# A change to a kernel

A Trainium2 kernel in raw Bass. Each change is traced through the code before it is run; then its result is given, and at the end why.

## The inputs

From the reference program:

~~~python
kernel_name = 'mk_gnn_resnorm_d4_gnn_r32_267b1c'
~~~

The reference program's inputs, by name, type and shape:

~~~text
x: float32 [3125, 128]
src: int32 [53125]
dst: int32 [53125]
edge_type_4: int32 [53125]
edge_weight: float32 [53125]
L0_gnn_Wq: float32 [5, 128, 128]
L0_gnn_bq: float32 [5, 128]
L0_gnn_Wk: float32 [5, 128, 128]
L0_gnn_bk: float32 [5, 128]
L0_gnn_Wv: float32 [5, 128, 128]
L0_gnn_bv: float32 [5, 128]
L0_gnn_Ws: float32 [5, 128, 128]
L0_gnn_bs: float32 [5, 128]
L0_gnn_ln_g: float32 [4, 128]
L0_gnn_ln_b: float32 [4, 128]
L1_gnn_W: float32 [4, 128, 128]
L1_gnn_attn: float32 [4, 4, 64]
L2_gnn_W1: float32 [128, 128]
L2_gnn_b1: float32 [128]
L2_gnn_W2: float32 [128, 128]
L2_gnn_b2: float32 [128]
L3_gnn_weight: float32 [128, 128]
L3_gnn_bias: float32 [128]
~~~

## The kernel

This version passes the check below. Parts that the changes do not touch are left out, as marked.

~~~python
import concourse.bass as bass
from concourse import mybir
from contextlib import ExitStack
NEG = -1.0e30
P = 128
N = 3125
D = 128
H = 4
HD = D // H
R = 4
CONVS = 5
EDGES = 53125
TG = 32
QG = TG // 4
GROUPS = -(-EDGES // (P * TG))
T = GROUPS * TG
BW = 512
NB = -(-(N + P) // BW)
NPAD = NB * BW
ROW = H * (TG + 1)
RW = D + 2 * H
NT = NPAD // P
SCALE = 1.0 / float(HD) ** 0.5
EPS = 1.0e-5
# ... lines 25 to 30 stand in the diff
    q_tab = nc.dram_tensor("q_tab", [NPAD, D], f32).ap()
# ... lines 32 to 37 stand in the diff
    def sem(name):
        if name not in sems:
            sems[name] = nc.alloc_semaphore(name)
        return sems[name]
    def recycle():
# ... lines 43 to 45 left out
            if n not in kept:
                del sems[n]
        with nc.Block():
# ... lines 49 to 54 stand in the diff
            skip_runtime_bounds_check_because="a destination is at most N, the one of the padding")
        return v
    with root:
        def gsb(name, shape, dt=f32):
            return root.enter_context(nc.sbuf_tensor(name, shape, dt))
# ... lines 60 to 65 stand in the diff
        ones = gsb("ones", [P, P])
        mean_w = gsb("mean_w", [P, P])
        head_sel = gsb("head_sel", [P, P])
# ... lines 69 to 74 left out
        with ExitStack() as scope:
            def sb(name, shape, dt=f32):
                return scope.enter_context(nc.sbuf_tensor(name, shape, dt))
# ... lines 78 to 80 left out
            first_f = sb("first_f", [P, T])
# ... lines 82 to 91 left out
            with nc.Block() as block:
# ... lines 93 to 105 left out
                def _(act):
                    act.wait_ge(sem("setup_zero"), 1)
                    for tab in sum_tab:
                        for b in range(NB):
                            act.dma_start(tab[b * BW:(b + 1) * BW, :].rearrange("(j p) f -> p j f", p=P),
                                          zero[:, :].unsqueeze(1).to_broadcast([P, 4, D])).then_inc(sem("zeroed"), 16)
                        act.dma_start(tab[NPAD:NPAD + P, :], zero[:, :]).then_inc(sem("zeroed"), 16)
                @block.gpsimd
                def _(pool):
                    nc.gpsimd.iota(iota_i[:, :], pattern=[[1, P]], base=0, channel_multiplier=0)
                    nc.gpsimd.iota(part_i[:, :], pattern=[[0, P]], base=0,
                                   channel_multiplier=1).then_inc(iota_done, 1)
                @block.vector
                def _(dve):
# ... lines 120 to 139 left out
                    dve.wait_ge(in_sem, 16 * (5 + 3 * H + 4))
                    v.tensor_copy(dst_f[:, :], dst_ci[:, :])
                    v.tensor_copy(seg_f[:, :, :], seg_i[:, :, :])
# ... lines 143 to 148 stand in the diff
                        link(v.tensor_tensor(o, blocks(seg_f[:, 0, :], P), blocks(seg_f[:, k, :], P), ALU.not_equal))
                    for o in (rstF, rstB):
                        link(v.tensor_scalar(o[:, :], o[:, :], NEG, None, ALU.mult))
                    for o, a, b in ((blocks(rowrF[:, :], ROW), 2, 3), (blocks(rowrB[:, :], ROW)[:, :, ::-1], 0, 1)):
                        for h in range(H):
                            at = h * (TG + 1) + (1 if a == 2 else 0)
# ... lines 155 to 160 stand in the diff
                          F=many, B=many, rowF=few, rowB=few, CF=few, CB=few, sumF=few, sumB=few,
                          ini_row=([C, 2, P], f32), ini=([P, 2, C], f32), m=([P, P], f32), d=([P, P], f32),
                          ex=([P, P], f32), keep=([P, 2, P], bf16), row_keep=([C, 2, ROW], bf16),
# ... lines 164 to 168 left out
        PIECES = ["tails", "carries", "maxima", "sum_tails", "sum_carries", "weights", "end"]
        LAG = QG + 4
        def linker(dve, tag, C, G, piece):
# ... lines 172 to 176 left out
            def done():
                after = PIECES[PIECES.index(piece) + 1]
# ... lines 179 to 258 left out
            v.tensor_scalar(b["keep"][:, 0, :], rstF[:, ds(g * P, P)], 0.0, None, ALU.is_equal)
            v.tensor_scalar(b["keep"][:, 1, :], rstB[:, ds(g * P, P)], 0.0, None, ALU.is_equal)
# ... lines 261 to 301 left out
            v.tensor_tensor(b["factor"][:, :], b["total"][:, :], b["ini"][:, 0, :], ALU.mult)
# ... lines 303 to 338 left out
            nc.tensor.matmul(pX[:, 128:128 + C], head_sel[:, :], b["factor"][:, :], start=True, stop=True)
            nc.tensor.transpose(pX[:, 0:128], b["ex"][:, :], ident[:, :]).then_inc(sem(tag + "att_turned"), 1)
        def copy_weights(act, b, tag, par, G, pX):
            act.wait_ge(sem(tag + "att_turned"), G + 1)
            nc.scalar.activation(b["attE"][:, par, :, :], pX[:, 0:128].rearrange("p (h t) -> p h t", h=H),
                                 ACT.Copy).then_inc(sem(tag + "attE"), 1)
# ... lines 345 to 365 left out
        def turns_between(pe, b, tag, q, G, pM, pX):
            if q == 1:
                turn_carries(pe, b, tag, G, pM, 1)
            if q == 2:
                turn_sum_tails(pe, b, tag, G, pM)
            if q == 3:
                turn_weights(pe, b, tag, G, pX)
        def shifted(g, q, par, by):
            step, q = divmod(q + by, QG)
            g = g + step if step else g
            if isinstance(g, int) and not 0 <= g < GROUPS:
                return None
            return g, q, par if step % 2 == 0 else 1 - par
# ... lines 379 to 382 left out
        def halved(g, par):
            return (g - par) // 2
        LAST = GROUPS - 1
        def all_turns(eng, turn, tail=LAG):
            def group(g, par):
                for q in range(QG):
                    turn(g, q, par)
# ... lines 390 to 398 left out
        def gather_group(pool, tag, l, g, par, tab, idx_all, idx_now, rows, read="alpha", used="msg"):
# ... lines 400 to 420 left out
            last.then_inc(sem(tag + "taken"), 1)
            dve.wait_ge(sem(tag + "taken"), l * GROUPS + g + 1)
# ... lines 423 to 432 left out
        def conv_project(l, sb, pb):
            w = sb("w", [P, 4 * D])
            bias = sb("bias", [P, 3 * D])
            stage = sb("stage", [P, 2, 4, 3 * D])
            pp = [pb(f"pp{i}", [P, 512]) for i in range(4)]
            loaded, prod, copied = sem("proj_w"), sem("proj_prod"), sem("proj_copied")
# ... lines 439 to 441 left out
            with nc.Block() as block:
# ... lines 443 to 458 left out
                def _(pe):
                    pe.wait_ge(loaded, 32 * (l + 1))
                    for t in range(nt):
                        if t >= 4:
                            pe.wait_ge(copied, l * nt + t - 3)
                        nc.tensor.matmul(pp[t % 4][:, 0:3 * D], xT[:, t * P:(t + 1) * P], w[:, 0:3 * D],
                                         start=True, stop=True).then_inc(prod, 1)
                @block.vector
                def _(dve):
                    dve.wait_ge(loaded, 32 * (l + 1))
                    for t in range(nt):
# ... lines 470 to 474 left out
                        nc.vector.tensor_tensor(stage[:, b % 2, t % 4, :], pp[t % 4][:, 0:3 * D], bias[:, :],
                                                ALU.add).then_inc(copied, 1)
# ... lines 477 to 508 stand in the diff
                            at = bases(sp, g * TG + 4 * q)
                            if not (skip(g) and q < 4):
                                sp.wait_ge(sem(tag + "qx"), n - 3)
                                settle(sp)
# ... lines 513 to 531 stand in the diff
                        pe.wait_ge(sem(f"{tag}qwin{q % 4}"), 64 * ((l * GROUPS + g) * (QG // 4) + q // 4 + 1))
# ... lines 533 to 643 stand in the diff
                        rows_there(dve, l, halved(g, par), par, q)
                        s = par * TG + 4 * q
                        if not (skip(g) and q == 0):
                            dve.wait_ge(sem(tag + "alpha"), n)
                        v.tensor_tensor(prodb[:, :, :], kv[:, s:s + 4, 0:D], pQ[q % 2][:, :, :],
                                        ALU.mult).then_inc(sem(tag + "prod"), 1)
                    def score(g, q, par):
                        dve.wait_ge(sem(tag + "prod"), quad(g, q) + 1)
# ... lines 652 to 695 stand in the diff
                    v.memset(sm["sumB"][:, :, :], 0.0)
# ... lines 697 to 704 stand in the diff
            ps = [pb(f"ns_p{i}", [P, BW]) for i in range(3)]
            pm = [pb(f"ns_m{i}", [P, BW]) for i in range(4)]
            pv = pb("ns_v", [NB, BW])
# ... lines 708 to 715 left out
            with nc.Block() as block:
                @block.sync
                def _(sp):
# ... lines 719 to 723 left out
                    if kind == "last":
                        sp.wait_ge(S_("skip"), o + NB)
# ... lines 726 to 750 left out
                def _(act):
# ... lines 752 to 760 left out
                    if kind == "conv":
                        for b in range(NB):
                            act.wait_ge(S_("cols"), 16 * (l + 1))
                            act.wait_ge(S_("norm"), o + b + 1)
                            a.activation(s[:, blk(b)], h[:, blk(b)], ACT.Gelu, bias=cols[:, 2:3],
                                         scale=cols[:, 1:2]).then_inc(S_("act"), 1)
                @block.vector
                def _(dve):
# ... lines 769 to 783 left out
                    for b in range(NB):
                        dve.wait_ge(S_("spread"), o + b + 1)
                        to = h if kind == "conv" else xT
# ... lines 787 to 791 left out
        def conv_nodes(l, kind, sb, pb, acc, w):
            tag = "n0_"
            v, a = nc.vector, nc.scalar
            def pre(eng, what, ps, S_, o, blk):
                if what == "tensor":
                    for b in range(NB):
                        if b >= 3:
                            eng.wait_ge(S_("sum"), o + b - 2)
                        nc.tensor.matmul(ps[b % 3][:, :], w[:, 3 * D:4 * D], xT[:, blk(b)], start=True,
                                         stop=True).then_inc(S_("skip"), 1)
                elif kind == "last":
                    for b in range(NB):
                        eng.wait_ge(S_("sum"), o + b + 1)
                        a.activation(acc[:, blk(b)], acc[:, blk(b)], ACT.Gelu).then_inc(S_("gelu"), 1)
            def form(dve, h, s, ps, cols, S_, o, blk):
                out_ = acc if kind == "last" else h
                for b in range(NB):
                    dve.wait_ge(S_("skip"), o + b + 1)
# ... lines 810 to 820 left out
            node_stage(tag, l, kind, sb, pb, dict(
                cols=col0[ds(l, 1), :, :].rearrange("l p n -> (l p) n"), pre=pre, form=form))
        def maker(scope, space, suffix):
# ... lines 824 to 830 stand in the diff
                    w = conv_project(l, lambda name, *a: (wide if name == "w" else narrow)(name, *a),
                                     maker(part, nc.psum_tensor, kind))
                with ExitStack() as part:
# ... lines 834 to 836 left out
        def rel_project(sb, pb):
            wcat = sb("wcat", [P, R, RW])
            wt = sb("wt", [P, R, P])
            at = sb("at", [P, R, 2 * H])
# ... lines 841 to 846 left out
            copied, dsts = sem("rp_copied"), sem("rp_dsts")
            stored = [sem("rp_stored0"), sem("rp_stored1")]
            with nc.Block() as block:
                @block.sync
                def _(sp):
                    sp.dma_start(wcat[:, :, 0:D], w1).then_inc(loaded, 16)
                    sp.dma_start(wt[:, :, :], w1T).then_inc(loaded, 16)
                    sp.dma_start(at[:, :, :], a1.rearrange("o r k h -> o r (k h)")).then_inc(loaded, 16)
                    for b in range(NB):
                        sp.wait_ge(copied, 8 * (b + 1))
                        for r in range(R):
                            first = r * NPAD + b * BW
# ... lines 859 to 893 left out
                def _(dve):
                    for b in range(NB):
                        dve.wait_ge(copied, 8 * (b + 1))
                        if b >= 2:
                            dve.wait_ge(stored[b % 2], 80 * (b // 2))
                        v.tensor_copy(ad[:, b % 2, :, :].rearrange("p j (r h) -> p j r h", h=H),
                                      stage[:, b % 2, :, :, D + H:RW]).then_inc(dsts, 1)
        def rel_edges(sb, pb, acc, deg, type_f, mask, last_mask, cuts, idx1):
            tag = "r_"
            rows = sb("rows", [P, 2 * TG, RW])
            S = sb("S", [P, 2 * TG, P])
            minus_rel = sb("minus_rel", [P, 2, TG])
            away = sb("away", [P, 2, 4, P])
            ST = sb("ST", [P, 2, 4, P])
# ... lines 908 to 910 left out
            wide = sb("wide", [P, 2, 4, D])
            msg = sb("msg", [P, 2, 4, D])
# ... lines 913 to 929 left out
                def _(pool):
                    gather_all(pool, lambda g, par: gather_group(pool, tag, 0, g, par, rel_tab, idx1, idx_now, rows))
# ... lines 932 to 948 left out
                    def scores_turn(g, q, par):
                        n = quad(g, q)
                        pe.wait_ge(sem(tag + "S"), n + 1)
                        if not (skip(g) and q == 0):
                            pe.wait_ge(sem(tag + "ST"), n)
                        for j in range(4):
                            last = nc.tensor.transpose(pT[:, j, :], S[:, par * TG + 4 * q + j, :], ident[:, :])
                        last.then_inc(sem(tag + "turned"), 1)
                    def scores(g, q, par):
                        n = quad(g, q)
                        pe.wait_ge(sem(tag + "ST"), n + 1)
# ... lines 960 to 968 left out
                        pe.wait_ge(sem(tag + "msg"), m + 1)
                        if not (skip(g) and q < 2):
                            pe.wait_ge(sem(tag + "acc"), 4 * (m - 1))
# ... lines 972 to 988 left out
                        last.then_inc(sem(tag + "agg"), 1)
# ... lines 990 to 1010 left out
                            act.wait_ge(sem(tag + "taken"), g + 1)
# ... lines 1012 to 1014 left out
                        last.then_inc(sem(tag + "away"), 1)
                        act.wait_ge(sem(tag + "away"), n + 1)
                        if not (isinstance(g, int) and g < 2):
                            act.wait_ge(sem(tag + "agg"), n - 2 * QG + 1)
                        s = par * TG + 4 * q
                        nc.scalar.activation(S[:, s:s + 4, :], away[:, q % 2, :, :], ACT.Relu, bias=ones[:, 0:1],
                                             scale=-1.0).then_inc(sem(tag + "S"), 1)
                    def st_copy(g, q):
                        n = quad(g, q)
                        act.wait_ge(sem(tag + "turned"), n + 1)
                        if not (skip(g) and q < 2):
                            act.wait_ge(sem(tag + "qx"), n - 1)
                        nc.scalar.activation(ST[:, q % 2, :, :], pT[:, :, :], ACT.Copy
                                             ).then_inc(sem(tag + "ST"), 1)
# ... lines 1029 to 1031 left out
                            act.wait_ge(sem(tag + "attE"), g + 1)
                        if not (skip(g) and q < 2):
                            act.wait_ge(sem(tag + "msg"), m - 1)
# ... lines 1035 to 1037 left out
                                             ).then_inc(sem(tag + "wide"), 1)
# ... lines 1039 to 1065 left out
                        dve.wait_ge(sem(tag + "wide"), m + 1)
                        if not (skip(g) and q < 2):
                            dve.wait_ge(sem(tag + "agg"), m - 1)
                        s = par * TG + 4 * q
                        v.tensor_tensor(msg[:, q % 2, :, :], rows[:, s:s + 4, 0:D], wide[:, q % 2, :, :],
                                        ALU.mult).then_inc(sem(tag + "msg"), 1)
                    def take(g, par):
                        v.tensor_scalar(minus_rel[:, par, :], rel[:, ds(g * TG, TG)], -1.0, None, ALU.mult
                                        ).then_inc(sem(tag + "taken"), 1)
# ... lines 1075 to 1077 left out
                            dve.wait_ge(sem(tag + "agg"), m + 1)
                        if not (skip(g) and q == 0 and j == 0):
                            dve.wait_ge(sem(tag + "acc"), 4 * m + j)
                            dve.wait_ge(sem(tag + "deg"), 4 * m + j)
                        win = acc[:, ds(at[j], P)]
                        v.tensor_tensor(win, win, pA[q % 2][:, j, :], ALU.add).then_inc(sem(tag + "acc"), 1)
# ... lines 1084 to 1114 left out
                        dve.wait_ge(sem(tag + "agg"), g * QG + 7 + k)
# ... lines 1116 to 1130 left out
                        dve.wait_ge(sem(tag + "attE"), G + 1)
                        link(v.tensor_tensor(carried[:, :], carried[:, :], pM[:, 128:128 + R], ALU.mult))
                        link(v.tensor_scalar(carried[:, :], carried[:, :], cuts_now[:, 0, :], None, ALU.mult))
                        dve.wait_ge(sem(tag + "acc"), 4 * QG * G)
# ... lines 1135 to 1180 left out
                    dve.wait_ge(sem(tag + "clear"), 1)
# ... lines 1182 to 1194 left out
                def _(sp):
                    sp.dma_start(tc_i[:, :], type_c).then_inc(sem("rt_in"), 16)
                    sp.dma_start(ends_i[:, 0, :], dst_c).then_inc(sem("rt_in"), 16)
                    for k, row in enumerate((first_row, last_row, last_prev)):
                        sp.dma_start(ends_i[:, 1 + k, :], row.to_broadcast([P, T])).then_inc(sem("rt_in"), 16)
                    for h in range(H):
                        sp.dma_start(tr_i[h * TG:(h + 1) * TG, :], type_r).then_inc(sem("rt_in"), 16)
# ... lines 1202 to 1231 left out
                def _(dve):
                    dve.wait_ge(sem("rn_sd"), 2)
                    v.reciprocal(dinv_n[:, :], dinv_n[:, :])
                    v.reciprocal(dinv_f[:, :], dinv_f[:, :])
# ... lines 1236 to 1289 left out
                def _(sp):
                    for b in range(NB):
                        sp.wait_ge(copied, 4 * (b + 1))
                        sp.dma_start(h_tab[b * BW:(b + 1) * BW, :].rearrange("(j p) f -> p j f", p=P),
                                     stage[:, b % 2, :, :]).then_inc(stored[b % 2], 16)
                    sp.wait_ge(stored[0], 16 * ((NB + 1) // 2))
                    sp.wait_ge(stored[1], 16 * (NB // 2))
                @block.tensor
                def _(pe):
                    for t in range(NT):
                        if t >= 4:
                            pe.wait_ge(copied, t - 3)
                        nc.tensor.matmul(pp[t % 4][:, :], x[:, t * P:(t + 1) * P], w[:, :], start=True,
                                         stop=True).then_inc(prod, 1)
# ... lines 1304 to 1315 left out
            S = sb("S", [P, 2, 4, P])
# ... lines 1317 to 1324 left out
                def _(pool):
                    gather_all(pool, lambda g, par: gather_group(pool, tag, 0, g, par, h_tab, src_all, idx_now, rows,
                                                                 "agg", "agg"))
# ... lines 1328 to 1332 left out
                            pe.wait_ge(sem(tag + "S"), n + 1)
                            rows_there(pe, turn, half, par, q)
                            if not (skip(g) and q < 2):
                                pe.wait_ge(sem(tag + "acc"), 4 * (n - 1))
# ... lines 1337 to 1339 left out
                            last.then_inc(sem(tag + "agg"), 1)
# ... lines 1341 to 1349 left out
                            dve.wait_ge(sem(tag + "agg"), quad(g, q) - 1)
# ... lines 1351 to 1354 left out
                        last.then_inc(sem(tag + "S"), 1)
# ... lines 1356 to 1358 left out
                        dve.wait_ge(sem(tag + "agg"), n + 1)
                        for j in range(4):
                            if not (first and j == 0):
                                dve.wait_ge(sem(tag + "acc"), 4 * n + j)
                            win = acc[:, ds(at[j], P)]
                            v.tensor_tensor(win, win, pA[q % 2][:, j, :], ALU.add).then_inc(sem(tag + "acc"), 1)
                    v.memset(acc[:, :], 0.0).then_inc(sem(tag + "clear"), 1)
                    dve.wait_ge(sem(tag + "clear"), 1)
# ... lines 1367 to 1383 left out
                def _(sp):
                    for to, source in pairs:
                        sp.dma_start(to, source).then_inc(sem(tag), 16)
                    sp.wait_ge(sem(tag), 16 * len(pairs))
# ... lines 1388 to 1429 left out
                                def _(pe):
                                    own(pe, xT, ps, S_, blk)
# ... lines 1432 to 1445 left out
                                def _(act):
                                    for b in range(NB):
                                        act.wait_ge(S_("neg"), b + 1)
                                        a.activation(tmp[0][:, blk(b)], tmp[0][:, blk(b)], ACT.Exp).then_inc(S_("exp"), 1)
# ... lines 1450 to 1464 left out
            before = sb("before", [P, P])
# ... lines 1466 to 1529 left out
                            pe.wait_ge(sem(tag + "built"), n + 1)
# ... lines 1531 to 1561 left out
                    def take(g):
                        take_group(dve, tag, 0, g, [(now["rel"][:, :], rel, 1), (now["ew"][:, :], ew, 1),
                                                    (now["src"][:, :], src_f, 1)])
# ... lines 1565 to 1571 left out
                        v.tensor_scalar(Sw[:, q % 2, j, :], iota_row[:, :], now["rel"][:, t:t + 1],
                                        now["ew"][:, t:t + 1], ALU.is_equal, ALU.mult)
# ... lines 1574 to 1576 left out
                            ins.then_inc(sem(tag + "built"), 1)
# ... lines 1578 to 1583 left out
                            dve.wait_ge(sem(tag + "built"), n + 1)
# ... lines 1585 to 1603 left out
                                                   op1=ALU.mult).then_inc(sem(tag + "first"), 1)
                            if nxt:
                                build(*nxt, 2)
                            dve.wait_ge(sem(tag + "first"), n + 1)
# ... lines 1608 to 1628 left out
        def scatter_layer():
            v = nc.vector
            tag = "w_"
            with ExitStack() as keep:
                wide = maker(keep, nc.sbuf_tensor, "_w")
# ... lines 1634 to 1636 left out
                    def _(sp):
                        sp.dma_start(w[:, :], w3).then_inc(sem("w_in"), 16)
                        sp.dma_start(ew[:, :], ew_c).then_inc(sem("w_in"), 16)
                        sp.wait_ge(sem("w_in"), 32)
                        sp.wait_ge(sem("zeroed"), 16 * 8 * (NB + 1))
# ... lines 1642 to 1645 left out
                with ExitStack() as part:
                    sb = maker(part, nc.sbuf_tensor, tag)
                    parts = sb("parts", [P, 2, 8, 4, D])
                    def fetch(eng, S_, tables):
                        for b in range(NB):
                            if b >= 2:
                                eng.wait_ge(S_("summed"), b - 1)
# ... lines 1653 to 1656 left out
                    def pre(eng, what, ps, S_, o, blk):
                        if what != "tensor":
                            return
                        for b in range(NB):
                            eng.wait_ge(S_(f"parts{b % 2}"), 128 * (b // 2 + 1))
                            if b >= 3:
                                eng.wait_ge(S_("z"), 2 * (b - 3) + 1)
# ... lines 1664 to 1668 left out
                    def form(dve, h, s, ps, cols, S_, o, blk):
                        for b in range(NB):
# ... lines 1671 to 1675 left out
                                                   ).then_inc(S_("z"), 1)
                            dve.wait_ge(S_("z"), 2 * b + 2)
# ... lines 1678 to 1683 stand in the diff
        recycle()
        with ExitStack() as scope:
            dinv_f = scope.enter_context(nc.sbuf_tensor("dinv_f", [P, NPAD], f32))
            dinv_n = scope.enter_context(nc.sbuf_tensor("dinv_n", [P, NT], f32))
# ... lines 1688 to 1692 left out
        with nc.Block() as block:
            @block.sync
            def _(sp):
                sp.dma_start(out, xT[:, 0:N]).then_inc(sem("stored"), 16)
                sp.wait_ge(sem("stored"), 16)
_INS = ["xT_in", "src_c", "src_row", "dst_c", "dst_row", "prev_row", "next_row", "first_row", "first_next", "last_row",
        "last_prev", "type_c", "type_r", "ew_c", "w0", "b0", "col0", "w1", "w1T", "a1", "w2", "b2", "w3", "b3"]
def kernel(**inputs):
# ... lines 1701 to 1706 left out
    src = np.concatenate([z["src"], np.zeros(pad, np.int32)])
# ... lines 1708 to 1711 left out
    nxt = np.concatenate([dst[1:], np.full(1, -1, np.int32)])
# ... lines 1713 to 1745 left out
~~~

## The check

Each version is built for the chip and then run in the instruction-level simulator with its race detector on. The run must end, and the outputs must be finite and agree with the reference within bounds. A version can fail by a data race, a semaphore race, a deadlock, NaN or inf, wrong values, a read of memory that it has not written, or a refusal by the build. The simulator fills memory that was never written with NaN and refuses most reads of bytes that still belong to an earlier tile. The race detector takes semaphore waits and drains, with what follows from them, as order. Queue order serves between TensorE's matmuls and transposes, except in the row-tile case below; on another engine it does not order a compute instruction's write after an earlier compute instruction's read, whatever the distance. It also counts as data races, when nothing orders them, two engines on one PSUM bank and 32-partition quadrant, reads included; two matmuls from different row tiles of one tiling mode into one bank and quadrant; and two Pool instructions in which different Q7 cores both read or both write the same 16 partitions, the cores being counted from each operand's start partition. A wait on an engine's compute instruction covers its earlier compute instructions. Most reads of SBUF or PSUM bytes last written under another tensor's name are refused, padding included.

## Change 1, to the kernel above

~~~diff
--- before.py
+++ after.py
@@ -25,6 +25,7 @@
 def gnn_kernel(nc, xT_in, src_c, src_row, dst_c, dst_row, prev_row, next_row, first_row, first_next, last_row,
                last_prev, type_c, type_r, ew_c, w0, b0, col0, w1, w1T, a1, w2, b2, w3, b3, out):
     f32, i32, bf16 = mybir.dt.float32, mybir.dt.int32, mybir.dt.bfloat16
+    u8, f8 = mybir.dt.uint8, mybir.dt.float8e4
     ALU, ACT, AX = mybir.AluOpType, mybir.ActivationFunctionType, mybir.AxisListType
     ds = bass.ds
     kv_tab = nc.dram_tensor("kv_tab", [NPAD, 2 * D], f32).ap()
@@ -32,6 +33,8 @@
     rel_tab = nc.dram_tensor("rel_tab", [R * NPAD, RW], f32).ap()
     adst_tab = nc.dram_tensor("adst_tab", [NPAD, R * H], f32).ap()
     h_tab = nc.dram_tensor("h_tab", [NPAD, D], f32).ap()
+    st_tab = nc.dram_tensor("st_tab", [GROUPS * P, TG * P], u8).ap()
+    s_tab = nc.dram_tensor("s_tab", [GROUPS * P, TG * P], u8).ap()
     sum_tab = [nc.dram_tensor(f"sum_tab{k}", [NPAD + P, D], f32).ap() for k in range(8)]
     root = ExitStack()
     sems = {}
@@ -49,6 +52,16 @@
             pass
     def settle(eng):
         eng.sem_inc(sem(f"settled_{eng.engine.name}"), 1)
+    def base(eng, first):
+        _, v = nc.values_load_multi_w_load_instructions(
+            base_i[0:1, ds(first, 1)], engines=[eng.engine], min_val=0, max_val=N,
+            skip_runtime_bounds_check_because="a destination is at most N, the one of the padding")
+        return v[0]
+    def offsets(eng, first):
+        _, v = nc.values_load_multi_w_load_instructions(
+            off_i[0:1, ds(first, 4)], engines=[eng.engine], min_val=0, max_val=3 * P,
+            skip_runtime_bounds_check_because="every node has an edge to itself, so 128 edges span at most 128 nodes")
+        return v
     def bases(eng, first):
         _, v = nc.values_load_multi_w_load_instructions(
             base_i[0:1, ds(first, 4)], engines=[eng.engine], min_val=0, max_val=N,
@@ -60,6 +73,7 @@
         xT = gsb("xT", [P, NPAD])
         src_all = gsb("src_all", [P, T], i32)
         base_i = gsb("base_i", [1, T], i32)
+        off_i = gsb("off_i", [1, T], i32)
         rel = gsb("rel", [P, T])
         iota_row = gsb("iota_row", [P, P])
         ident = gsb("ident", [P, P])
@@ -143,6 +157,9 @@
                     v.tensor_copy(edge_f[:, :, :], edge_i[:, :, :])
                     link(v.tensor_copy(first_f[:, :], first_b[:, :]))
                     link(v.tensor_tensor(rel[:, :], dst_f[:, :], first_f[:, :], ALU.subtract))
+                    fours = first_f[0:1, :].rearrange("p (n j) -> p n j", j=4)
+                    v.tensor_tensor(off_i[:, :].rearrange("p (n j) -> p n j", j=4), fours,
+                                    fours[:, :, 0:1].to_broadcast([1, T // 4, 4]), ALU.subtract)
                     def blocks(t, n):
                         return t.rearrange("p (g e) -> p g e", e=n)
                     for o, k in ((blocks(rstF[:, :], P), 1), (blocks(rstB[:, :], P)[:, :, ::-1], 2)):
@@ -155,6 +172,61 @@
                             link(v.tensor_tensor(o[:, :, at:at + TG], blocks(edge_f[:, a, :], TG),
                                                  blocks(edge_f[:, b, :], TG), ALU.not_equal))
                             link(v.tensor_scalar(o[:, :, at:at + TG], o[:, :, at:at + TG], NEG, None, ALU.mult))
+        def one_hot_tables():
+            with ExitStack() as part:
+                sb, pb = maker(part, nc.sbuf_tensor, "_o"), maker(part, nc.psum_tensor, "_o")
+                v = nc.vector
+                ident8 = sb("ident8", [P, P], f8)
+                st8 = sb("st8", [P, 2, TG * P], f8)
+                s8 = sb("s8", [P, 2, TG, P], f8)
+                pT = [pb(f"pT{i}", [P, 4, P]) for i in range(4)]
+                built, turned, copied = sem("o_built"), sem("o_turned"), sem("o_copied")
+                st_out, s_out = [sem("o_st_out0"), sem("o_st_out1")], [sem("o_s_out0"), sem("o_s_out1")]
+                with nc.Block() as block:
+                    @block.vector
+                    def _(dve):
+                        v.tensor_copy(ident8[:, :], ident[:, :], saturate=False)
+                        for g in range(GROUPS):
+                            if g >= 2:
+                                dve.wait_ge(s_out[g % 2], 16 * (g // 2))
+                                dve.wait_ge(turned, QG * (g - 1))
+                            v.tensor_tensor(s8[:, g % 2, :, :], iota_row[:, :].unsqueeze(1).to_broadcast([P, TG, P]),
+                                            rel[:, g * TG:(g + 1) * TG].unsqueeze(2).to_broadcast([P, TG, P]),
+                                            ALU.is_equal, saturate=False).then_inc(built, 1)
+                    @block.tensor
+                    def _(pe):
+                        for n in range(T // 4):
+                            g, q = divmod(n, QG)
+                            pe.wait_ge(built, g + 1)
+                            if n >= 4:
+                                pe.wait_ge(copied, n - 3)
+                            for j in range(4):
+                                last = nc.tensor.matmul(pT[n % 4][:, j, :], s8[:, g % 2, 4 * q + j, :], ident8[:, :],
+                                                        start=True, stop=True)
+                            last.then_inc(turned, 1)
+                    @block.scalar
+                    def _(act):
+                        for n in range(T // 4):
+                            g, q = divmod(n, QG)
+                            if q == 0 and g >= 2:
+                                act.wait_ge(st_out[g % 2], 16 * (g // 2))
+                            act.wait_ge(turned, n + 1)
+                            nc.scalar.activation(st8[:, g % 2, q * 4 * P:(q + 1) * 4 * P],
+                                                 pT[n % 4][:, :, :].rearrange("p j e -> p (j e)"), ACT.Copy,
+                                                 saturate=False).then_inc(copied, 1)
+                    @block.sync
+                    def _(sp):
+                        for g in range(GROUPS):
+                            sp.wait_ge(built, g + 1)
+                            sp.dma_start(s_tab[g * P:(g + 1) * P, :],
+                                         s8[:, g % 2, :, :].rearrange("p t e -> p (t e)").bitcast(u8)
+                                         ).then_inc(s_out[g % 2], 16)
+                            sp.wait_ge(copied, (g + 1) * QG)
+                            sp.dma_start(st_tab[g * P:(g + 1) * P, :], st8[:, g % 2, :].bitcast(u8)
+                                         ).then_inc(st_out[g % 2], 16)
+                        for k in range(2):
+                            sp.wait_ge(st_out[k], 16 * ((GROUPS + 1 - k) // 2))
+                            sp.wait_ge(s_out[k], 16 * ((GROUPS + 1 - k) // 2))
         def softmax_buffers(sb, C):
             few, many = ([C, H, TG + 1], f32), ([P, C, P], f32)
             shapes = dict(L=([P, P], f32), Lc=many if C > 1 else ([P, 1], f32), pen=([P, C, P] if C > 1 else [P, 1], bf16),
@@ -477,32 +549,39 @@
             return w
         def conv_edges(l, sb, pb, acc):
             tag = "c_"
+            SUM = LAG + 1
+            OUT = LAG + 2
             kv = sb("kv", [P, 2 * TG, 2 * D])
-            S = sb("S", [P, 2 * TG, P])
-            ST = sb("ST", [P, 2, 4, P])
+            st8 = sb("st8", [P, 2, TG * P], f8)
+            s8 = sb("s8", [P, 2, TG * P], f8)
+            S = sb("S", [P, 2, 4 * P])
+            ST = sb("ST", [P, 2, 4 * P])
             qwin = sb("qwin", [P, 4, 4, D])
             prodb = sb("prodb", [P, 4, D])
-            wide = sb("wide", [P, 2, 4, D])
             msg = sb("msg", [P, 2, 4, D])
             idx_now = sb("idx_now", [P, 2, TG], i32)
-            minus_rel = sb("minus_rel", [P, 2, TG])
-            away = sb("away", [P, 2, 4, P])
+            factor_now = sb("factor_now", [P, 2, 1])
+            blank = sb("blank", [P, 4 * P], bf16)
             sm = softmax_buffers(sb, 1)
-            pT = [pb(f"pT{i}", [P, 4, P]) for i in range(2)]
             pQ = [pb(f"pQ{i}", [P, 4, D]) for i in range(2)]
-            pA = [pb(f"pA{i}", [P, 4, P]) for i in range(2)]
+            pA = [pb(f"pA{i}", [P, 4 * P]) for i in range(2)]
             pM = pb("pM", [P, 512])
-            pX = pb("pX", [P, 512])
             def quad(g, q):
                 return (l * GROUPS + g) * QG + q
             def skip(g):
                 return isinstance(g, int) and g == 0
+            def nth(g, par):
+                return l * ((GROUPS + 1) // 2 - par) + halved(g, par) + 1
             with nc.Block() as block:
                 @block.gpsimd
                 def _(pool):
                     gather_all(pool, lambda g, par: gather_group(pool, tag, l, g, par, kv_tab, src_all, idx_now, kv))
                 @block.sync
                 def _(sp):
+                    def scatter_rows(g, par):
+                        sp.dma_start(st8[:, par, :].bitcast(u8), st_tab[ds(g * P, P), :]).then_inc(sem(f"{tag}st_in{par}"), 16)
+                    def sum_rows(g, par):
+                        sp.dma_start(s8[:, par, :].bitcast(u8), s_tab[ds(g * P, P), :]).then_inc(sem(f"{tag}s_in{par}"), 16)
                     def group(g, par):
                         for q in range(QG):
                             n = quad(g, q)
@@ -513,19 +592,29 @@
                             for j in range(4):
                                 sp.dma_start(qwin[:, q % 4, j, :], q_tab[ds(at[j], P), :]
                                              ).then_inc(sem(f"{tag}qwin{q % 4}"), 16)
-                    group(0, 0)
-                    with sp.Fori(1, GROUPS) as g:
-                        group(g, None)
+                            if q == 1 and not skip(g):
+                                if not (isinstance(g, int) and g < 3):
+                                    sp.wait_ge(sem(tag + "S"), quad(g - 2, 0))
+                                    settle(sp)
+                                sum_rows(g - 1, 1 - par)
+                            if q == 4 and not (isinstance(g, int) and g == LAST):
+                                if not skip(g):
+                                    sp.wait_ge(sem(tag + "ST"), quad(g, 0))
+                                    settle(sp)
+                                scatter_rows(g + 1, 1 - par)
+                    scatter_rows(0, 0)
+                    for g in range(3):
+                        group(g, g % 2)
+                    with sp.Fori(1, (GROUPS - 1) // 2 - 1) as k:
+                        group(2 * k + 1, 1)
+                        group(2 * k + 2, 0)
+                    group(LAST - 1, 1)
+                    group(LAST, 0)
+                    sp.wait_ge(sem(tag + "S"), quad(LAST - 1, 0))
+                    settle(sp)
+                    sum_rows(LAST, 0)
                 @block.tensor
                 def _(pe):
-                    def scores_turn(g, q, par):
-                        n = quad(g, q)
-                        pe.wait_ge(sem(tag + "S"), n + 1)
-                        if not (skip(g) and q < 2):
-                            pe.wait_ge(sem(tag + "ST"), n - 1)
-                        for j in range(4):
-                            last = nc.tensor.transpose(pT[q % 2][:, j, :], S[:, par * TG + 4 * q + j, :], ident[:, :])
-                        last.then_inc(sem(tag + "turned"), 1)
                     def scores(g, q, par):
                         n = quad(g, q)
                         pe.wait_ge(sem(tag + "ST"), n + 1)
@@ -533,111 +622,110 @@
                         if not (skip(g) and q < 2):
                             pe.wait_ge(sem(tag + "prod"), n - 1)
                         for j in range(4):
-                            last = nc.tensor.matmul(pQ[q % 2][:, j, :], ST[:, q % 2, j, :], qwin[:, q % 4, j, :],
-                                                    start=True, stop=True)
+                            last = nc.tensor.matmul(pQ[q % 2][:, j, :], ST[:, q % 2, j * P:(j + 1) * P],
+                                                    qwin[:, q % 4, j, :], start=True, stop=True)
                         last.then_inc(sem(tag + "qx"), 1)
                     def sums(g, q, par):
                         m = quad(g, q)
+                        at = offsets(pe, g * TG + 4 * q)
+                        pe.wait_ge(sem(tag + "S"), m + 1)
                         pe.wait_ge(sem(tag + "msg"), m + 1)
                         if not (skip(g) and q < 2):
-                            pe.wait_ge(sem(tag + "acc"), 4 * (m - 1))
+                            pe.wait_ge(sem(tag + "out"), m - 1)
+                        if skip(g) and q == 0:
+                            pe.wait_ge(sem(tag + "clear"), 2 * (l + 1))
+                        nc.tensor.matmul(pA[q % 2][:, :], blank[:, 0:P], blank[:, :], start=True, stop=False)
                         for j in range(4):
-                            last = nc.tensor.matmul(pA[q % 2][:, j, :], msg[:, q % 2, j, :],
-                                                    S[:, par * TG + 4 * q + j, :], start=True, stop=True)
+                            to = pA[q % 2][:, 0:P] if j == 0 else pA[q % 2][:, ds(at[j], P)]
+                            last = nc.tensor.matmul(to, msg[:, q % 2, j, :], S[:, q % 2, j * P:(j + 1) * P],
+                                                    start=False, stop=j == 3)
                         last.then_inc(sem(tag + "agg"), 1)
                     def turn(g, q, par):
-                        nxt, after, late = (shifted(g, q, par, by) for by in (2, 1, -LAG))
+                        after, late = (shifted(g, q, par, by) for by in (1, -SUM))
                         if started(g):
                             G = l * GROUPS + g - 1
                             turns_first(pe, sm, tag, q, par, G, pM)
                         if after:
                             scores(*after)
-                        if nxt:
-                            scores_turn(*nxt)
                         if started(g):
-                            turns_between(pe, sm, tag, q, G, pM, pX)
+                            turns_between(pe, sm, tag, q, G, pM, pM)
                         if late:
                             sums(*late)
-                    scores_turn(0, 0, 0)
-                    scores_turn(0, 1, 0)
                     scores(0, 0, 0)
-                    all_turns(pe, turn, LAG + 1)
+                    all_turns(pe, turn, OUT)
                 @block.scalar
                 def _(act):
-                    def build(g, q, par):
+                    def scatter_cast(g, q, par):
                         n = quad(g, q)
                         if q == 0:
-                            act.wait_ge(sem(tag + "taken"), l * GROUPS + g + 1)
-                        for j in range(4):
-                            last = nc.scalar.activation(away[:, q % 2, j, :], iota_row[:, :], ACT.Abs,
-                                                        bias=minus_rel[:, par, 4 * q + j:4 * q + j + 1])
-                        last.then_inc(sem(tag + "away"), 1)
-                        act.wait_ge(sem(tag + "away"), n + 1)
-                        if not (isinstance(g, int) and g < 2):
-                            act.wait_ge(sem(tag + "agg"), n - 2 * QG + 1)
-                        s = par * TG + 4 * q
-                        nc.scalar.activation(S[:, s:s + 4, :], away[:, q % 2, :, :], ACT.Relu, bias=ones[:, 0:1],
-                                             scale=-1.0).then_inc(sem(tag + "S"), 1)
-                    def st_copy(g, q):
-                        n = quad(g, q)
-                        act.wait_ge(sem(tag + "turned"), n + 1)
+                            act.wait_ge(sem(f"{tag}st_in{par}"), 16 * nth(g, par))
                         if not (skip(g) and q < 2):
                             act.wait_ge(sem(tag + "qx"), n - 1)
-                        nc.scalar.activation(ST[:, q % 2, :, :], pT[q % 2][:, :, :], ACT.Copy
+                        settle(act)
+                        nc.scalar.activation(ST[:, q % 2, :], st8[:, par, q * 4 * P:(q + 1) * 4 * P], ACT.Copy
                                              ).then_inc(sem(tag + "ST"), 1)
-                    def spread(g, q, par):
+                    def sum_cast(g, q, par):
                         m = quad(g, q)
                         if q == 0:
-                            act.wait_ge(sem(tag + "attE"), l * GROUPS + g + 1)
+                            act.wait_ge(sem(f"{tag}s_in{par}"), 16 * nth(g, par))
                         if not (skip(g) and q < 2):
-                            act.wait_ge(sem(tag + "msg"), m - 1)
-                        src = sm["attE"][:, par, :, 4 * q:4 * q + 4].rearrange("p h t -> p t h")
-                        nc.scalar.activation(wide[:, q % 2, :, :].rearrange("p t (h f) -> p t h f", h=H),
-                                             src.unsqueeze(3).to_broadcast([P, 4, H, HD]), ACT.Copy
-                                             ).then_inc(sem(tag + "wide"), 1)
+                            act.wait_ge(sem(tag + "agg"), m - 1)
+                        settle(act)
+                        nc.scalar.activation(S[:, q % 2, :], s8[:, par, q * 4 * P:(q + 1) * 4 * P], ACT.Copy
+                                             ).then_inc(sem(tag + "S"), 1)
+                    def put_out(g, q, par):
+                        m = quad(g, q)
+                        at = base(act, g * TG + 4 * q)
+                        if q == 0:
+                            act.wait_ge(sem(tag + "factor"), l * GROUPS + g + 1)
+                        act.wait_ge(sem(tag + "agg"), m + 1)
+                        if not (skip(g) and q == 0):
+                            act.wait_ge(sem(tag + "out"), m)
+                        settle(act)
+                        col = acc[:, ds(at, 1)]
+                        if q == 0:
+                            nc.scalar.activation(col, col, ACT.Copy, scale=factor_now[:, par, :]
+                                                 ).then_inc(sem(tag + "scaled"), 1)
+                            act.wait_ge(sem(tag + "scaled"), l * GROUPS + g + 1)
+                            settle(act)
+                        nc.scalar.activation(col, pA[q % 2][:, 0:1], ACT.Identity, bias=col)
+                        nc.scalar.activation(acc[:, 1:][:, ds(at, 4 * P - 1)], pA[q % 2][:, 1:4 * P], ACT.Copy
+                                             ).then_inc(sem(tag + "out"), 1)
                     def turn(g, q, par):
-                        far, nxt, late = (shifted(g, q, par, by) for by in (3, 2, -LAG))
+                        far, late, last = (shifted(g, q, par, by) for by in (2, -LAG, -OUT))
                         G = l * GROUPS + g - 1
                         if started(g) and q == 0:
                             copy_alpha(act, sm, tag, G, pM)
                         if started(g) and q == 2:
                             exps(act, sm, tag, G, SCALE)
                         if late:
-                            spread(*late)
-                        if nxt:
-                            st_copy(*nxt[:2])
+                            sum_cast(*late)
+                        if last:
+                            put_out(*last)
+                        if far:
+                            scatter_cast(*far)
                         if started(g) and q == 3:
-                            copy_weights(act, sm, tag, 1 - par, G, pX)
-                        if far:
-                            build(*far)
-                    build(0, 0, 0)
-                    build(0, 1, 0)
-                    st_copy(0, 0)
-                    st_copy(0, 1)
-                    build(0, 2, 0)
-                    all_turns(act, turn, LAG + 1)
+                            copy_weights(act, sm, tag, 1 - par, G, pM)
+                            nc.scalar.activation(factor_now[:, 1 - par, :], pM[:, 128:129], ACT.Copy
+                                                 ).then_inc(sem(tag + "factor"), 1)
+                    scatter_cast(0, 0, 0)
+                    scatter_cast(0, 1, 0)
+                    all_turns(act, turn, OUT)
                 @block.vector
                 def _(dve):
                     v = nc.vector
                     def weigh(g, q, par):
                         m = quad(g, q)
-                        dve.wait_ge(sem(tag + "wide"), m + 1)
+                        if q == 0:
+                            dve.wait_ge(sem(tag + "attE"), l * GROUPS + g + 1)
                         if not (skip(g) and q < 2):
                             dve.wait_ge(sem(tag + "agg"), m - 1)
                         s = par * TG + 4 * q
-                        v.tensor_tensor(msg[:, q % 2, :, :], kv[:, s:s + 4, D:2 * D], wide[:, q % 2, :, :],
-                                        ALU.mult).then_inc(sem(tag + "msg"), 1)
-                    def take(g, par):
-                        v.tensor_scalar(minus_rel[:, par, :], rel[:, ds(g * TG, TG)], -1.0, None, ALU.mult
-                                        ).then_inc(sem(tag + "taken"), 1)
-                    def add(g, q, at, j):
-                        m = quad(g, q)
-                        if j == 0:
-                            dve.wait_ge(sem(tag + "agg"), m + 1)
-                        if not (skip(g) and q == 0 and j == 0):
-                            dve.wait_ge(sem(tag + "acc"), 4 * m + j)
-                        win = acc[:, ds(at[j], P)]
-                        v.tensor_tensor(win, win, pA[q % 2][:, j, :], ALU.add).then_inc(sem(tag + "acc"), 1)
+                        att = sm["attE"][:, par, :, 4 * q:4 * q + 4].rearrange("p h t -> p t h")
+                        heads = lambda x: x.rearrange("p t (h f) -> p t h f", h=H)
+                        v.tensor_tensor(heads(msg[:, q % 2, :, :]), heads(kv[:, s:s + 4, D:2 * D]),
+                                        att.unsqueeze(3).to_broadcast([P, 4, H, HD]), ALU.mult
+                                        ).then_inc(sem(tag + "msg"), 1)
                     def products(g, q, par):
                         n = quad(g, q)
                         dve.wait_ge(sem(tag + "qx"), n + 1)
@@ -652,44 +740,20 @@
                         v.tensor_reduce(sm["alpha"][:, par, :, 4 * q:4 * q + 4].rearrange("p h t -> p t h"),
                                         prodb[:, :, :].rearrange("p t (h f) -> p t h f", h=H), AX.X,
                                         ALU.add).then_inc(sem(tag + "alpha"), 1)
-                    def rescale(g):
-                        G = l * GROUPS + g
-                        _, at = nc.values_load_multi_w_load_instructions(
-                            base_i[0:1, ds(g * TG, 1)], engines=[dve.engine], min_val=0, max_val=N,
-                            skip_runtime_bounds_check_because="a destination")
-                        dve.wait_ge(sem(tag + "attE"), G + 1)
-                        if not skip(g):
-                            dve.wait_ge(sem(tag + "acc"), 4 * QG * G)
-                        col = acc[:, ds(at[0], 1)]
-                        v.tensor_scalar(col, col, pX[:, 128:129], None, ALU.mult).then_inc(sem(tag + "scaled"), 1)
-                        dve.wait_ge(sem(tag + "scaled"), G + 1)
-                        settle(dve)
                     def turn(g, q, par):
-                        nxt, late, last = (shifted(g, q, par, by) for by in (4, -LAG, -LAG - 1))
+                        late = shifted(g, q, par, -LAG)
                         G = l * GROUPS + g - 1
-                        at = bases(dve, last[0] * TG + 4 * last[1]) if last else None
-                        if last:
-                            add(last[0], last[1], at, 0)
                         if scored(g):
                             products(g, q, par)
                         if started(g):
                             softmax_early(dve, sm, tag, q, g - 1, G, pM)
-                        if last:
-                            add(last[0], last[1], at, 1)
                         if late:
                             weigh(*late)
-                        if last:
-                            add(last[0], last[1], at, 2)
                         if scored(g):
                             score(g, q, par)
-                        if last:
-                            add(last[0], last[1], at, 3)
-                        if nxt and nxt[1] == 0:
-                            take(nxt[0], nxt[2])
                         if started(g):
                             softmax_late(dve, sm, tag, q, g - 1, G, pM, None)
-                            if q == 4:
-                                rescale(g - 1)
+                    v.memset(blank[:, :], 0.0)
                     v.memset(acc[:, :], 0.0).then_inc(sem(tag + "clear"), 1)
                     v.memset(sm["rowF"][:, :, :], NEG)
                     v.memset(sm["sumF"][:, :, :], 0.0)
@@ -697,8 +761,7 @@
                     v.memset(sm["rowB"][:, :, :], NEG).then_inc(sem(tag + "clear"), 1)
                     dve.wait_ge(sem(tag + "clear"), 2 * (l + 1))
                     settle(dve)
-                    take(0, 0)
-                    all_turns(dve, turn, LAG + 1)
+                    all_turns(dve, turn, OUT)
         def node_stage(tag, l, kind, sb, pb, extra):
             h = sb("ns_h", [P, NPAD])
             s = sb("ns_s", [P, NPAD])
@@ -824,7 +887,7 @@
             return lambda name, shape, dt=f32: scope.enter_context(space(name + suffix, shape, dt))
         def conv_layer(l, kind):
             with ExitStack() as keep:
-                acc = maker(keep, nc.sbuf_tensor, kind)("acc", [P, NPAD])
+                acc = maker(keep, nc.sbuf_tensor, kind)("acc", [P, NPAD + P])
                 with ExitStack() as part:
                     wide = maker(keep, nc.sbuf_tensor, kind)
                     narrow = maker(part, nc.sbuf_tensor, kind)
@@ -1678,6 +1741,7 @@
                             v.tensor_tensor(t, t, xT[:, blk(b)], ALU.add).then_inc(S_("h"), 1)
                     node_stage("n3_", 0, "weighted", sb, maker(part, nc.psum_tensor, tag),
                                dict(cols=b3, pre=pre, form=form, fetch=fetch))
+        one_hot_tables()
         with nc.Fori(0, CONVS - 1) as l:
             conv_layer(l, "conv")
         conv_layer(CONVS - 1, "last")
~~~

### Trace

1. Constants: GROUPS = 13, T = 416, QG = 8, NB = 7, NPAD = 3584, LAG = 12, SUM = 13, OUT = 14, LAST = 12. Hunks in order:
- Names `u8`, `f8`.
- DRAM `st_tab`, `s_tab`, [1664, 4096] u8.
- Loaders `base` (from `base_i`) and `offsets` (from `off_i`, bound 384).
- Global `off_i` [1, 416] i32.
- DVE fills `off_i` from `first_f`.
- `one_hot_tables`: `ident8`, `s8`, `st8`, four `pT` banks, `o_*` semaphores.
- `conv_edges` buffers: `st8`, `s8`, smaller `S`, flattened `ST`, `factor_now`, `blank`; `pT`, `pX`, `wide`, `away` removed; `nth`.
- SP loads tables on `st_in{par}`, `s_in{par}`; `scores_turn` removed.
- PE `sums` accumulates at register offsets; ACT casts and `put_out`; `pM` replaces `pX`; DVE loses `take`, `add`.
- `rescale` removed, `blank` memset.
- DVE tail is OUT.
- `acc` widened to 3712.
- Call of `one_hot_tables`.

2. `off_i`. Its read of `first_f` follows two `link(...)` calls; the body of `link` is left out. PE reads it blocks later. Tile j of a quad starts at most j·128 nodes after tile 0, by the self-edge statement in the code, so `ds(at[j], P)` ends at column 512 at most, inside one bank.

3. `one_hot_tables`. Is a slot rewritten early? `s8` at g = 2 waits `s_out[0]` ≥ 16 and `turned` ≥ 8: the store and the eight quads of group 0. At g = 12 the values are 96 and 88, meaning group 10. `pT[n % 4]` at n = 4 waits `copied` ≥ 1, at n = 103 ≥ 100 (copy 99, same bank). `st8` at g = 2 waits `st_out[0]` ≥ 16. `ident8` precedes the first `built` increment on DVE, so PE's wait covers it. The final waits are 16·7 and 16·6, matching seven even and six odd groups. The matmul gives `s8ᵀ` in fp32 PSUM, and 0 and 1 are exact in fp8. The `saturate` argument is a builder matter; the Trainium skill does not say.

4. SP coverage: groups 0 to 2, `Fori(1, 5)` gives 3 to 10, then 11 and 12. `scatter_rows` loads 0, then g + 1 for g = 0..11; `sum_rows` loads g − 1 for g = 1..12, then 12. All thirteen of each are loaded. `nth` for l = 1: par 0, g = 0 gives 7 + 1 = 8; par 1, g = 1 gives 6 + 1 = 7. Both agree with the counts.

5. Table slots. `scatter_rows(g + 1)` overwrites the slot of g − 1 after `ST` ≥ `quad(g, 0)`, which is every cast of g − 1. `sum_rows(g - 1)` overwrites the slot of g − 3 after `S` ≥ `quad(g - 2, 0)`; the last one waits `quad(11, 0)`, freeing group 10. One DMA is in flight per semaphore, as the Trainium skill "DMA: Bandwidth & Descriptors" asks for a wait of 16 to mean landed data. Can SP stall the pipeline? At (g, 1) it needs `sum_cast(g − 3, 7)`, in ACT turn (g − 1, 3), which needs no `qwin` of group g. The load is first needed in turn (g, 4). The `st8` load at (g, 4) is needed in turn (g, 6), and its wait was met by the cast in turn (g − 1, 5).

6. Turn schedule for quad m: `sum_cast` and `weigh` at m + 12, `sums` at m + 13, `put_out` at m + 14. `sum_cast` and `weigh` wait `agg` ≥ m − 1, PE turn m + 11. `sums` waits `S`, `msg` ≥ m + 1 and `out` ≥ m − 1, all from turn m + 12. `put_out` waits `agg` ≥ m + 1. `scatter_cast(t + 2)` waits `qx` ≥ t + 1, PE turn t − 1. `copy_weights` waits on PE's own turn t, whose earlier `scores(t + 1)` needs only turn t − 1 work. Each wait points backwards. m = 103 is put out in turn 117, the fourteenth tail turn (104..117). The tail code of `all_turns` is left out.

7. Removed waits. `taken`, `turned`, `away`, `wide`, `acc` lose producer and printed consumer together for `c_`. The body of `gather_group` is left out; its printed defaults are `alpha` and `msg`, both still raised.

8. `pA`. The `blank` matmul has `start=True` and writes all 512 columns on 128 partitions. By the Trainium skill "PSUM — Partial Sum Buffer", it clears the bank's bits and then sets them on what it writes, so the four `start=False` matmuls add onto zeros. `blank` is set before the memset that raises `clear`, and PE waits `clear` ≥ 2(l + 1). ACT reads only after `agg`; PE returns to the bank only after `out` ≥ m − 1, raised by the last ACT read of quad m − 2.

9. `acc` values. Does the Copy over columns at + 1 .. at + 511 erase a sum? Destinations are treated as sorted, so earlier quads hold non-zero sums only up to column `at`, and that column is added through `bias=col`. The end is 3125 + 512 = 3637 ≤ 3712. `out` ≥ m orders `col` after the previous Copy; for m = 0 the memset is reached through `clear` then `agg`. The scale runs after all earlier groups and before the group's first add, where `rescale` stood, and `scaled` orders it before the add. The Identity and the Copy write disjoint columns.

10. `factor_now`. Group g is written in turn (g + 1, 3) and read in (g + 1, 6) after `factor` ≥ G + 1. The slot's previous reader, `put_out(g − 2, 0)`, was followed by the `scaled` wait.

11. `attE`, now read by DVE. `copy_weights` for g in turn (g + 1, 3) overwrites the slot of g − 2. `put_out` in that turn has m = 8g − 3 and waits `agg` ≥ 8g − 2, and that `sums` waited `msg` of (g − 1, 5), past every `weigh` of g − 2.

12. `pM` shared. ACT reads `pM[:, 128:129]` after raising `attE`: can the next PE write meet that read? ACT's `scatter_cast(g, 6)` in turn (g, 4) follows it, and PE's `scores(g, 6)` in turn (g, 5) waits on `ST`, so PE writes from then on are ordered, g = 12 included. Whether `turns_first` or the DVE softmax pieces touch `pM` at q = 4, and what `turn_weights` waits on, stands in lines left out. `turns_between` has no write past q = 3.

13. Space. PSUM is five banks in `conv_edges` and four in the tables. SBUF there loses about 44 KiB and gains about 27 KiB. Other stages gain 1664 bytes from `off_i`; their totals cannot be formed.

14. Weighing. No printed line yields a fault. The open points are unseen: `pM` use at q = 4, and builder acceptance of register-offset matmul outputs, a register-offset bias and fp8 outputs. The riskiest new access is the ACT read of `pM[:, 128:129]`, closed by `pe.wait_ge(sem(tag + "ST"), n + 1)`. The version is expected to pass.

Verdict before the run: it passes the check (chance of passing: 66 in 100).

### Result

The version passed the check. It also gave the right result on a Trainium2 chip.

## Why change 1 passed

A near version failed with a data race:

~~~text
PsumBankConflict: PSUM bank conflict (core 0): DVE READ(pA0conv) and the earlier Activation READ(pA0conv) both use PSUM bank 2, partitions 0-31, and nothing orders them: the earlier instruction is Activation instruction #192 and engine DVE is only synchronized with Activation instructions through #188.
Prior Instruction I-7012 : ACT Activation out=[dt.float32@accconv_set:R[Activation_tmp_7010][[3712, 128], [1, 511]]] in=[dt.float32@pA0conv_set+1:[[512, 128], [1, 511]], 0, 1, 0] func=ActivationFunctionType.Copy  update:S[c_out]++1
[cut]
~~~

From that version to this one (the hunks that bear on the fault; 4 others are left out):

~~~diff
--- before.py
+++ after.py
@@ -678,7 +677,17 @@
                         m = quad(g, q)
                         at = base(act, g * TG + 4 * q)
+                        if q == 0:
+                            act.wait_ge(sem(tag + "factor"), l * GROUPS + g + 1)
                         act.wait_ge(sem(tag + "agg"), m + 1)
                         if not (skip(g) and q == 0):
                             act.wait_ge(sem(tag + "out"), m)
+                        settle(act)
+                        col = acc[:, ds(at, 1)]
+                        if q == 0:
+                            nc.scalar.activation(col, col, ACT.Copy, scale=factor_now[:, par, :]
+                                                 ).then_inc(sem(tag + "scaled"), 1)
+                            act.wait_ge(sem(tag + "scaled"), l * GROUPS + g + 1)
+                            settle(act)
+                        nc.scalar.activation(col, pA[q % 2][:, 0:1], ACT.Identity, bias=col)
                         nc.scalar.activation(acc[:, 1:][:, ds(at, 4 * P - 1)], pA[q % 2][:, 1:4 * P], ACT.Copy
                                              ).then_inc(sem(tag + "out"), 1)
@@ -716,19 +727,4 @@
                                         att.unsqueeze(3).to_broadcast([P, 4, H, HD]), ALU.mult
                                         ).then_inc(sem(tag + "msg"), 1)
-                    def join(g, q, par):
-                        m = quad(g, q)
-                        at = base(dve, g * TG + 4 * q)
-                        dve.wait_ge(sem(tag + "agg"), m + 1)
-                        if not (skip(g) and q == 0):
-                            dve.wait_ge(sem(tag + "out"), m)
-                            dve.wait_ge(sem(tag + "joined"), m)
-                        col = acc[:, ds(at, 1)]
-                        if q == 0:
-                            dve.wait_ge(sem(tag + "factor"), l * GROUPS + g + 1)
-                            v.scalar_tensor_tensor(out=col, in0=col, scalar=factor_now[:, par, :],
-                                                   in1=pA[q % 2][:, 0:1], op0=ALU.mult, op1=ALU.add
-                                                   ).then_inc(sem(tag + "joined"), 1)
-                        else:
-                            v.tensor_tensor(col, col, pA[q % 2][:, 0:1], ALU.add).then_inc(sem(tag + "joined"), 1)
                     def products(g, q, par):
                         n = quad(g, q)
~~~

The easiest place to break is the evacuation of `pA[q % 2]` in `conv_edges`. Column 0 is added into `acc` while columns 1 to 511 are copied, and both parts lie in one PSUM bank. In this version `put_out` does both on ScalarE: `nc.scalar.activation(col, pA[q % 2][:, 0:1], ACT.Identity, bias=col)` and then the Copy that raises `out`. The bank has one reading engine, and TensorE returns to it only after `pe.wait_ge(sem(tag + "out"), m - 1)`.

The near version read column 0 on VectorE in `join`. That function waited `agg` ≥ m + 1 but `out` ≥ m only, which covers the Copy of quad m − 1 in the other bank; the Copy of quad m raises `out` to m + 1. The message names that Copy (I-7012: 511 columns of `pA0conv`, raising `c_out`) against a DVE read of the same bank, partitions 0-31. `join` is the only VectorE reader of `pA` among the differing lines.

The rule comes from the Trainium skill "PSUM — Partial Sum Buffer": two engines on one bank and quadrant collide on trn2, two reads at disjoint columns included, and colliding readers mostly get wrong data. The message agrees with it. The near version on a chip: not run.

The trace in hindsight. The forecast was right. Step 8 decided it: ScalarE reads `pA` after `agg`, and TensorE returns after `out` ≥ m − 1. It did not state that both reads being on one engine is what keeps the bank safe; step 14 ranked `pM[:, 128:129]` riskier.

Steps 2, 6, 7 and 12 rested on left-out lines (`link`, `all_turns`, `gather_group`, `turns_first`); step 9 assumed sorted destinations. The pass settles builder acceptance of register-offset matmul outputs, the register-offset bias, fp8 outputs and `saturate`, the SBUF totals, and that the detector found no conflict on `pM` at q = 4. The chip run gave the right result as well.

To carry over. When the evacuation of one PSUM bank and quadrant is split into parts, list every engine that reads there: either all parts run on one engine, or the second engine must be ordered after the first engine's read of the same trip, for example by a wait that covers it, even for disjoint columns.
